# A change to a kernel

A Trainium2 kernel in Tile. Each change is traced through the code before it is run; then its result is given, and at the end why.

## The inputs

From the reference program:

~~~python
kernel_name = 'mk_conv_seq_d2_conv_nchw512_f4ee38'
~~~

The reference program's inputs, by name, type and shape:

~~~text
x: float32 [8, 512, 32, 32]
L0_conv_gn_weight: float32 [512]
L0_conv_gn_bias: float32 [512]
L0_conv_w_qkv: float32 [1536, 512]
L0_conv_b_qkv: float32 [1536]
L0_conv_w_proj: float32 [512, 512]
L0_conv_b_proj: float32 [512]
L1_conv_gamma: float32 [512]
L1_conv_beta: float32 [512]
L1_conv_q_w: float32 [512, 512]
L1_conv_q_b: float32 [512]
L1_conv_k_w: float32 [512, 512]
L1_conv_k_b: float32 [512]
L1_conv_v_w: float32 [512, 512]
L1_conv_v_b: float32 [512]
L1_conv_p_w: float32 [512, 512]
L1_conv_p_b: float32 [512]
~~~

## The kernel

This version passes the check below. Parts that the changes do not touch are left out, as marked.

~~~python
from contextlib import ExitStack
import concourse.bass as bass
import concourse.tile as tile
from concourse import mybir
from concourse.bass import ds, ts
from concourse.masks import make_identity
from concourse._compat import with_exitstack
F32 = mybir.dt.float32
I32 = mybir.dt.int32
AF = mybir.ActivationFunctionType
ALU = mybir.AluOpType
AX = mybir.AxisListType
P = 128
EPS = 1e-5
ORDER = (1, 5, 2, 6, 7, 3, 4)
NBIG = 35
RECIPROCALS_MIN, RECIPROCALS_MAX = 1e-20, 1e20
PARAMS = ["gn_w0", "gn_b0", "bq0", "bk0", "bv0", "bp0", "gn_w1", "gn_b1", "bq1", "bk1", "bv1", "bp1"]
@with_exitstack
def two_attention_blocks_kernel(
    ctx: ExitStack,
    tc: tile.TileContext,
# ... lines 23 to 27 left out
):
    nc = tc.nc
    B, C, T = x.shape
    KC = C // P
    HT = T // 2
    NS = T // P
    const = ctx.enter_context(tc.tile_pool(name="const", bufs=1))
    small = ctx.enter_context(tc.tile_pool(name="small", bufs=3))
    par = const.tile([P, 4 * len(PARAMS)], F32, name="par")
    nc.scalar.dma_start(par, params)
    gm = const.tile([P, 2, P], F32, name="gm")
    nc.scalar.dma_start(gm, gmat.rearrange("l p m -> p l m"))
    ones = const.tile([P, 1], F32, name="ones")
    nc.vector.memset(ones, 1.0)
    fold = const.tile([P, 32], F32, name="fold")
    mhalf = const.tile([P, KC], F32, name="mhalf")
    nc.vector.memset(mhalf, -0.5)
    def matmul(*args, **kw):
        tc.keep_in_program_order(nc.tensor.matmul(*args, **kw))
    def transpose(*args):
        tc.keep_in_program_order(nc.tensor.transpose(*args))
    def pcols(name):
        i = 4 * PARAMS.index(name)
        return par[:, i : i + 4]
    def pcol(name, c):
        return pcols(name)[:, c : c + 1]
    ubias = const.tile([P, KC], F32, name="ubias")
    obias = [const.tile([P, KC], F32, name=f"obias{i}") for i in range(2)]
    dram = ctx.enter_context(tc.tile_pool(name="dram", bufs=1, space=bass.MemoryType.DRAM))
    products = {n: dram.tile([C, C], F32, name=f"product_{n}") for n in "mz"}
    weights = {"q": w[0], "k": w[1], "v": w[2], "p": w[3], **products}
    class GroupNorm:
        def __init__(self, layer, uid, pinned=False, halves=False):
            self.layer, self.uid, self.pinned, self.halves = layer, uid, pinned, halves
            self.mv = small.tile([P, KC, 2], F32, tag="mv", name=f"mv_{uid}")
            self.st = [None] * KC
        def half_stats(self, c, half, xh):
            if self.st[c] is None:
                self.st[c] = small.tile([P, 2, 6], F32, tag="bnst", bufs=8, name=f"bnst_{self.uid}_{c}")
            stats = nc.vector.bn_stats(self.st[c][:, half, :], xh)
            if self.pinned:
                tc.keep_in_program_order(stats)
        def end_stats(self, c):
            nc.vector.bn_aggr(self.mv[:, c, :], self.st[c])
        def stats(self, c, xt):
            for i in range(2):
                self.half_stats(c, i, xt[:, ts(i, HT)])
            self.end_stats(c)
        def over_group(self, ps, rhs):
            for cols in (ts(0, 64), ts(1, 64)) if self.halves else (slice(0, P),):
                matmul(ps[cols, :], gm[:, self.layer, cols], rhs, start=True, stop=True)
        def group_mean(self, ps):
            mean, var = self.mv[:, :, 0], self.mv[:, :, 1]
            self.over_group(ps, mean)
            self.gmean = small.tile([P, KC], F32, tag="gmean", name=f"gmean_{self.uid}")
            nc.vector.tensor_copy(self.gmean, ps)
            d = small.tile([P, KC], F32, tag="d", name=f"d_{self.uid}")
            nc.vector.tensor_sub(d, mean, self.gmean)
            d2 = small.tile([P, KC], F32, tag="d2", name=f"d2_{self.uid}")
            nc.vector.tensor_mul(d2, d, d)
            self.dv = small.tile([P, KC], F32, tag="dv", name=f"dv_{self.uid}")
            nc.vector.tensor_add(self.dv, d2, var)
        def affine(self, ps):
            self.over_group(ps, self.dv)
            ve = small.tile([P, KC], F32, tag="ve", name=f"ve_{self.uid}")
            nc.vector.tensor_scalar(ve, ps, EPS, None, ALU.add)
            rstd = small.tile([P, KC], F32, tag="rstd", name=f"rstd_{self.uid}")
            nc.gpsimd.tensor_tensor(rstd, ve, mhalf, ALU.pow)
            self.s = small.tile([P, KC], F32, tag="s", bufs=4, name=f"s_{self.uid}")
            nc.gpsimd.tensor_tensor(self.s, rstd, pcols(f"gn_w{self.layer}"), ALU.mult)
            ms = small.tile([P, KC], F32, tag="ms", name=f"ms_{self.uid}")
            nc.gpsimd.tensor_tensor(ms, self.gmean, self.s, ALU.mult)
            self.b = small.tile([P, KC], F32, tag="b", bufs=4, name=f"b_{self.uid}")
            nc.gpsimd.tensor_tensor(self.b, pcols(f"gn_b{self.layer}"), ms, ALU.subtract)
        def apply(self, engine, dst, src, c):
            s, b = self.s[:, c : c + 1], self.b[:, c : c + 1]
            if engine is nc.scalar:
                tc.keep_in_program_order(nc.scalar.activation(dst, src, AF.Identity, bias=b, scale=s))
            else:
                engine.tensor_scalar(dst, src, s, b, ALU.mult, ALU.add)
    def left_sums(lo, hi, s124, add, sub):
        n = len(lo)
        s1, s2, s4 = ([f(j) for j in range(n)] for f in s124)
        a11, a21, a12, a22 = [l[0] for l in lo], [l[1] for l in lo], [h[0] for h in hi], [h[1] for h in hi]
        steps = [lambda j=j: add(s1[j], a21[j], a22[j]) for j in range(n)]
        steps += [lambda j=j: sub(s2[j], s1[j], a11[j]) for j in range(n)]
        steps += [lambda j=j: sub(a21[j], a11[j], a21[j]) for j in range(n)]
        steps += [lambda j=j: sub(s4[j], a12[j], s2[j]) for j in range(n)]
        return {1: a11, 2: a12, 3: s4, 4: a22, 5: s1, 6: s2, 7: a21}, steps
    def right_sums(lo, hi, t124, sub):
        n = len(lo)
        t1, t2, t4 = ([f(j) for j in range(n)] for f in t124)
        b11, b12, b21, b22 = [l[0] for l in lo], [l[1] for l in lo], [h[0] for h in hi], [h[1] for h in hi]
        steps = [lambda j=j: sub(t1[j], b12[j], b11[j]) for j in range(n)]
        steps += [lambda j=j: sub(t2[j], b22[j], t1[j]) for j in range(n)]
        steps += [lambda j=j: sub(b12[j], b22[j], b12[j]) for j in range(n)]
        steps += [lambda j=j: sub(t4[j], b21[j], t2[j]) for j in range(n)]
        return {1: b11, 2: b21, 3: b22, 4: t4, 5: t1, 6: t2, 7: b12}, steps
    def main_path(ctx):
        big = ctx.enter_context(tc.tile_pool(name="big", bufs=NBIG))
        wpool = ctx.enter_context(tc.tile_pool(name="wpool", bufs=3))
        upool = ctx.enter_context(tc.tile_pool(name="upool", bufs=1))
        rpool = ctx.enter_context(tc.tile_pool(name="rpool", bufs=2))
        stretches = B * (2 * KC + 1)
        all_rows = dram.tile([stretches, 2, 4, P], F32, name="all_rows")
        taken = []
        apool = ctx.enter_context(tc.tile_pool(name="kept", bufs=2, space=bass.MemoryType.DRAM))
        spool = ctx.enter_context(tc.tile_pool(name="spill", bufs=2, space=bass.MemoryType.DRAM))
        ps_acc = ctx.enter_context(tc.tile_pool(name="ps_acc", bufs=2, space=bass.MemoryType.PSUM))
        def big_tile(name, shape=(P, T)):
            return big.tile(list(shape), F32, tag="big", name=name)
        def pair_tile(name):
            return big_tile(name, (P, 2, HT))
        def acc_tile(name):
            return ps_acc.tile([P, HT], F32, tag="acc", name=name)
        ps_pools = []
        ps_stack = ctx.enter_context(ExitStack())
        def psum_pools(stage, bufs):
            finish()
            ps_stack.close()
            ps_pools[:] = [
                ps_stack.enter_context(
                    tc.tile_pool(name=f"ps_{stage}_{n}", bufs=bufs, space=bass.MemoryType.PSUM)
                ) for n in "abc"
            ]
        def load_x(b, c, what):
            t = big_tile(f"{what}_{b}_{c}")
            nc.sync.dma_start(t, x[b, c * P : (c + 1) * P, :])
            return t
        background = []
        def run_background(n):
            for _ in range(min(n, len(background))):
                background.pop(0)()
        def all_background():
            run_background(len(background))
        tail = []
        def finish():
            while tail:
                tail.pop(0)()
        def wino(uid, mm, done, middle=(6, 2, 5, 7), hooks=(), after=(), back=2, early=None):
# ... lines 168 to 170 left out
            def u_tile(what, i):
                return upool.tile([P, HT], F32, tag=f"{what}{i}", bufs=2 if what == "t" else 1, name=f"{what}{i}_{uid}")
            def upper(t, i, what):
                t[i] = u_tile(what, i)
                nc.vector.tensor_add(t[i], ps["b", i], t1[i])
            def step(p):
                n = bank[p]
                for i in range(2):
                    start = (n, i) not in ps
                    if start:
                        ps[n, i] = ps_pools["abc".index(n)].tile([P, HT], F32, tag="ps", name=f"ps{n}{i}_{uid}")
# ... lines 182 to 196 left out
                    elif p == 3:
                        done(i, 0, 1, ps["c", i], u2[i])
                run_background(back)
                for f in hooks.pop(0) if hooks else ():
                    f()
            step(1)
            finish()
            for p in middle:
                step(p)
            tail.extend([lambda: step(4), lambda: step(3), *after])
        pin = tc.keep_in_program_order
        wdram = {n: dram.tile([P, 7, 2, C // 2], F32, name=f"sums_{n}") for n in weights}
        def weight_factors(t):
            return {p: t[:, ORDER.index(p), :, :] for p in range(1, 8)}
        def prepare(n):
            t = wpool.tile([P, 7, 2, C // 2], F32, tag="w", name=f"prepare_{n}")
            half = lambda kh, mh: weights[n][ts(kh, C // 2), ts(mh, C // 2)].rearrange("(k p) m -> p k m", p=P)
            f = weight_factors(t)
            for p, kh, mh in ((1, 0, 0), (7, 0, 1), (4, 1, 1), (2, 1, 0)):
                load = nc.sync.dma_start(f[p], half(kh, mh))
                if n == "v":
                    tc.keep_in_program_order(load)
            _, steps = left_sums(
                [(f[1], f[7])], [(f[2], f[4])], (lambda j: f[5], lambda j: f[6], lambda j: f[3]),
                lambda *a: tc.keep_in_program_order(nc.vector.tensor_add(*a)),
                lambda *a: tc.keep_in_program_order(nc.vector.tensor_sub(*a)),
            )
            return t, steps
        def keep(n, t):
            return nc.sync.dma_start(wdram[n], t)
        wdram2 = {n: dram.tile([P, 7, 7, P], F32, name=f"sums2_{n}") for n in "qkmvpz"}
        def second_sums(n, t, engine, pin=lambda ins: ins, inside=True):
# ... lines 229 to 233 left out
            else:
                u = wpool.tile([P, 4, 7, P], F32, tag="w", name=f"prepare2_{n}")
                s1, s2, s3, s4 = (u[:, i, :, :] for i in range(4))
            f2 = (a11, a12, s4, a22, s1, s2, s3)
            def store():
                for j, f in enumerate(f2):
                    pin(nc.sync.dma_start(wdram2[n][:, :, j, :], f))
# ... lines 241 to 250 left out
        def keep2(n, t):
            for f in second_sums(n, t, nc.gpsimd, inside=False)[1]:
                f()
# ... lines 254 to 262 left out
        def load_weight(pin=lambda ins: ins):
            n = uses.pop(0) if uses else None
            if n is not None:
                t = wpool.tile([P, 7 * C], F32, tag="w", name=f"w_{n[0]}_{len(uses)}")
# ... lines 267 to 275 left out
        def weight_part(n):
            name, t = loaded.pop(0)
            assert name == n
            return t
        def weight(n):
            return weight_factors(weight_part(n))
        def image_factors(h, uid, sub=nc.vector.tensor_sub):
            tiles = [pair_tile(f"t{i}_{uid}") for i in (1, 2, 4)]
            halves = lambda t: (t[:, :HT], t[:, HT:])
            return right_sums(
                [halves(t) for t in h[:2]], [halves(t) for t in h[2:]],
                [lambda j, t=t: t[:, j, :] for t in tiles], sub,
            )
        def by_channel(wf, hf, uid, done, **kw):
            def mm(p, i, ps, start):
                for k in range(2):
                    matmul(ps, wf[p][:, k, ts(i, P)], hf[p][k], start=start and k == 0, stop=k == 1, skip_group_check=True)
            wino(uid, mm, done, **kw)
        def z_factors():
            t, steps = prepare("z")
            sums = second_sums("z", t, nc.vector, pin, False)[1]
            load = lambda: load_weight(pin)
            return {5: steps, 6: sums[:2], 8: sums[2:4], 12: [sums[4], load, load]}
        def biased(out, bias):
            def done(i, r, c, ps, u):
                oc = 2 * r + i
                dst = out[oc][:, ts(c, HT)]
                if u is None:
                    nc.scalar.activation(dst, ps, AF.Identity, bias=bias[:, oc : oc + 1])
                else:
                    nc.vector.scalar_tensor_tensor(dst, ps, bias[:, oc : oc + 1], u, ALU.add, ALU.add)
            return done
        def channel_tiles(name):
            return [big_tile(f"{name}_{c}") for c in range(KC)]
        def conv(wf, hf, bias, name, **kw):
            out = channel_tiles(name)
            by_channel(wf, hf, name, biased(out, bias), **kw)
            return out
        def inner_factors(hf, uid, pin=lambda ins: ins, engine=nc.gpsimd):
            f, steps = {}, []
            for p in ORDER:
                t = big_tile(f"inner{p}_{uid}", (P, 4, 2 * P))
                t1, t2, t3, t4 = (t[:, i, :] for i in range(4))
                b11, b12, b21, b22 = (hf[p][k][:, ts(i, 2 * P)] for k in range(2) for i in range(2))
                f[p] = {1: b11, 2: b21, 3: b22, 4: t4, 5: t1, 6: t2, 7: t3}
                def make(engine=engine, ops=((t1, b12, b11), (t2, b22, t1), (t3, b22, b12), (t4, b21, t2))):
                    for dst, x, y in ops:
                        pin(engine.tensor_tensor(dst, x, y, ALU.subtract))
                steps.append(make)
            return f, steps
        def query_factors(f, uid):
            t = big_tile(f"inner_{uid}", (P, 4, 2 * P))
            s1, s2, s3, s4 = (t[:, i, :] for i in range(4))
            a11, a21, a12, a22 = (f[k][:, ts(i, 2 * P)] for k in range(2) for i in range(2))
            for dst, x, y, op in (
                (s1, a21, a22, ALU.add), (s2, s1, a11, ALU.subtract), (s3, a11, a21, ALU.subtract),
                (s4, a12, s2, ALU.subtract),
            ):
                tc.keep_in_program_order(nc.gpsimd.tensor_tensor(dst, x, y, op))
            return {1: a11, 2: a12, 3: s4, 4: a22, 5: s1, 6: s2, 7: s3}
        def inner_steps(uid, parity, k, mm, add, y, x, extra, after7, final, early=(), defer=None, flush=None, between=(), order=None):
            ps, tmp = {}, {}
            def bank(n):
                ps[n] = ps_pools["abc".index(n)].tile([P, 2, 2 * P], F32, tag="ps", name=f"ps{n}_{uid}")[:, :k, :]
            def keep_tmp(what, tag):
                tmp[what] = upool.tile([P, 2, 2 * P], F32, tag=f"{tag}{parity}", name=f"{what}_{uid}")[:, :k, :]
                return tmp[what]
            def put(dst, n, at):
                if x is None:
                    (d,) = dst
                    nc.scalar.copy(d, ps[n])
                else:
                    add(dst, ps[n], x(*at))
# ... lines 349 to 386 left out
            def run():
                if order is None:
                    step(1)
                    finish()
                    steps = [6, 5, *between, 2, 7] if between else [6, 2, 5, 7]
                else:
                    three, four, *rest = tail
                    tail.clear()
                    steps = [{-3: three, -4: four}.get(j, j) for j in order] + rest
                for g in early:
                    g()
                for j in steps:
                    j() if callable(j) else step(j)
                for g in after7:
# ... lines 401 to 404 left out
        def conv2(n, f, bias, name, hooks=(), after=(), by_tokens=False, alone=False, own=None):
            out = channel_tiles(name)
            hooks = list(hooks)
            def blocks(places, r, cc):
                if len(places) == 2 and places[0][0] == places[1][0] and places[0][1] < places[1][1]:
                    t = out[2 * places[0][0] + r].rearrange("p (c q n) -> p c q n", c=2, q=2)
                    return [t[:, :, cc, :]]
                return [
                    out[2 * i + r].rearrange("p (c q n) -> p c q n", c=2, q=2)[:, c : c + 1, cc, :] for i, c in places
                ]
            def add(dst, ps, x, parts=None):
                n = max(len(dst), len(x))
                pin = (lambda ins: ins) if parts is None or 0 in parts else tc.keep_in_program_order
                for i in range(n) if parts is None else parts:
                    d = dst[i] if len(dst) == n else dst[0][:, i : i + 1, :]
                    psi = ps[:, i : i + 1, :] if n > 1 else ps
                    xi = x[i] if len(x) == n else x[0][:, i : i + 1, :]
                    if isinstance(d, tuple):
                        d, oc = d
                        nc.vector.scalar_tensor_tensor(d, psi, bias[:, oc : oc + 1], xi, ALU.add, ALU.add)
                    else:
                        pin(nc.vector.tensor_add(d, psi, xi))
            def more(dst, x, y, r, cc):
                (d,), (x,), (y,) = (blocks([at], r, cc) for at in (dst, x, y))
                nc.gpsimd.tensor_tensor(d, x, y, ALU.add)
            def biased_half(i, c):
                if bias is not None:
                    for r in range(2):
                        oc = 2 * i + r
                        t = out[oc][:, ts(c, HT)]
                        tc.keep_in_program_order(nc.scalar.activation(t, t, AF.Identity, bias=bias[:, oc : oc + 1]))
            def pair(s, products, y, x, final, **kw):
                def written(r, cc):
                    to = blocks(y, r, cc)
                    if s < 3 or bias is None:
                        return to
                    return [(t, 2 * i + r) for t, (i, _) in zip(to, y)]
                def weight_of(i, j):
                    if own:
                        return own(products[i], j)
                    return weights2[s // 2][:, (0, 2, 0, 1)[s] + i, j - 1, :]
                def mm(ps, j, start):
                    for i, p in enumerate(products):
                        wt = weight_of(i, j)
                        if not by_tokens:
                            matmul(ps[:, i, :], wt, f[p][j], start=start and i == 0, stop=True, skip_group_check=True)
                            continue
                        for h in range(2):
                            matmul(
                                ps[:, i, ts(h, P)], f[p][j][:, ts(h, P)], wt,
                                start=start and (i, h) == (0, 0), stop=True, skip_group_check=True,
                            )
                def extra(r, cc, read, done):
                    if products == (7,):
                        if read:
                            more((0, 1), (0, 1), (1, 1), r, cc)
                        if done:
                            more((1, 1), (1, 0), (1, 1), r, cc)
# ... lines 463 to 473 left out
            if not own:
                weights2.append(weight_part((n, 1)))
            ahead, end = pair(
                3, (3, 4), [(0, 1), (1, 0)], [(0, 1), (1, 0)], [*load, *after],
                order=(-3, 6, 5, -4, 7, 2) if alone else (-3, 6, -4, 2, 5, 7),
            )
            pair(
                2, (7,), [(1, 0)], [(0, 1)], [lambda: biased_half(1, 1)], flush=second, between=[lambda: ahead(1)],
            )[1]()
            end()
            return out
        def fold_keys(total, red, t):
            tc.keep_in_program_order(
                nc.vector.tensor_reduce(
                    red[:, ts(t, 32)], total.rearrange("p j (c b) -> p (j c) b", b=32), AX.X, ALU.add, apply_transpose=True
                )
            )
        def fold_tile(uid):
            return small.tile([P, 64], F32, tag="red", name=f"red_{uid}")
        def reciprocals(red, n, uid, across, queue):
# ... lines 494 to 497 left out
            recs = small.tile([64, 32], F32, tag="recs", name=f"recs_{uid}")[: 32 * n]
# ... lines 499 to 505 left out
            else:
                r = rpool.tile([P, 2, HT], F32, tag="r", bufs=1, name=f"r_{uid}")[:, :n]
# ... lines 508 to 511 left out
        def attention0(b, q, k, v, a, extra, store=None):
            n = 0
            scaled, behind, waiting, folded = [], [], [], 0
            for hp in range(KC):
                for tb in (0, 1) if hp < KC - 1 or store else (1, 0):
# ... lines 517 to 519 left out
                    for s in range(NS):
                        sc = ps_pools[(0, 2, 1)[n % 3]].tile([P, 2, HT], F32, tag="sc", name=f"sc_{uid}_{s}")
# ... lines 522 to 568 left out
                    def scale(hp=hp, dst=dst, red=red, n=folded, uid=uid, direct=direct, engine=engine, scaled=scaled):
                        r = reciprocals(red, n, uid, False, nc.scalar if direct else nc.sync)
                        scaled.append(lambda: tc.keep_in_program_order(engine.tensor_tensor(dst, dst, r, ALU.mult)))
                        if store:
                            scaled.append(lambda: store(hp))
# ... lines 574 to 582 left out
            return scaled, behind
        def scores1(f, gf, gsteps, first, uid, stats):
            scale = C**-0.5
            e = {(c, cc, r): pair_tile(f"e_{uid}_{c}{cc}{r}") for r in range(2) for c in range(2) for cc in range(2)}
            total = pair_tile(f"sum_{uid}")
            g2 = {1: first}
            def factors(p):
                g2[p] = query_factors(gf[p], f"{p}_{uid}")
            def blocks(at, r, cc):
                return [e[at[1], cc, at[0]][:, :, ts(r, 2 * P)]]
            def add(dst, ps, x):
                nc.vector.tensor_add(dst[0], ps, x[0])
            def more(dst, x, y, r, cc):
                tc.keep_in_program_order(
                    nc.gpsimd.tensor_tensor(blocks(dst, r, cc)[0], blocks(x, r, cc)[0], blocks(y, r, cc)[0], ALU.add)
                )
            def exps(r, c):
                for cc in (1, 0):
                    nc.scalar.activation(e[c, cc, r], e[c, cc, r], AF.Exp, scale=scale)
            def add_up(r, c):
                engine = nc.gpsimd if r == c else nc.vector
                on = lambda *a: lambda: tc.keep_in_program_order(engine.tensor_tensor(*a, ALU.add))
                dst, terms = total[:, r, :], [e[c, cc, r][:, i, :] for cc in range(2) for i in range(2)]
                if r == c:
                    return [on(dst, *terms[:2]), *(on(dst, dst, t) for t in terms[2:])]
                return [on(dst, dst, t) for t in terms]
            def product(s, p, y, x, before, small, after7=(), final=()):
                def mm(ps, j, start):
                    for i in range(2):
                        matmul(
                            ps[:, i, :], f[p][j][:, ts(i, P)], g2[p][j], start=start and i == 0, stop=True, skip_group_check=True
                        )
                def extra(r, cc, read, written):
                    if p == 6 and written:
                        more((0, 1), (1, 0), (1, 1), r, cc)
                    if p == 7 and written:
                        more((1, 1), (1, 0), (1, 1), r, cc)
# ... lines 620 to 623 left out
                run()
            product(0, 1, (1, 0), None, [2], stats[:3] + gsteps[:2])
            product(1, 2, (0, 0), (1, 0), [5], gsteps[2:4], (), [lambda: exps(0, 0)])
            product(2, 5, (1, 1), None, [6, 4], gsteps[4:] + stats[3:5])
            product(3, 6, (1, 0), (1, 0), [7, 3], [])
            product(4, 7, (1, 0), (1, 0), [], stats[5:7])
# ... lines 630 to 636 left out
            on = lambda *a: lambda: tc.keep_in_program_order(nc.gpsimd.tensor_tensor(*a))
            steps = [
                on(dst[cc], x[cc], y[cc], op) for dst, x, y, op in (
                    (b12, b22, b12, ALU.subtract), (t2, b12, b11, ALU.add), (t1, b22, t2, ALU.subtract),
# ... lines 641 to 643 left out
            fs = {1: b11, 2: b21, 3: b22, 4: t4, 5: t1, 6: t2, 7: b12}
            return total, {p: [x[:, i, :] for x in fs[p] for i in range(2)] for p in fs}, steps
        def values1(b, zf, ef, state, xt, uid, hooks):
            last = b == B - 1
            def mm(p, i, ps, start):
                cut = 2 if last and (p, i) == (3, 1) else 1
                for part in range(cut):
                    cols = ts(part, HT // cut)
                    for k in range(4):
                        matmul(
                            ps[:, cols], zf[p][i][:, ts(k, P)], ef[p][k][:, cols],
                            start=start and k == 0, stop=k == 3, skip_group_check=True,
                        )
            def added(xh, o, oc, pin=lambda ins: ins):
                pin(nc.vector.scalar_tensor_tensor(xh, o, obias[1][:, oc : oc + 1], xh, ALU.add, ALU.add))
            def early(i, u):
                xh = xt[i][:, ts(1, HT)]
                nc.vector.tensor_mul(u, u, state["r"][:, 1, :])
                added(xh, u, i)
            def done(i, row, c, ps, u):
# ... lines 664 to 680 left out
                nc.sync.dma_start(dst, xh)
            wino(f"av_{uid}", mm, done, middle=(2, 5, 6, 7), hooks=hooks, back=4, early=early if last else None)
        def norm_hooks(norm, uid):
            return [
                [], [all_background], [lambda: norm.group_mean(acc_tile(f"gmean_{uid}")[:, :KC])],
                [lambda: norm.affine(acc_tile(f"gvar_{uid}")[:, :KC])],
            ]
        def by_head(v):
            return lambda s, head: v[head // 2][:, s * P + head % 2 * 64 : s * P + head % 2 * 64 + 64]
        def raw(n, i):
            ts_ = [pair_tile(f"raw{n}_{h}") for h in range(2)]
            for kc in range(KC):
                nc.sync.dma_start(ts_[kc // 2][:, kc % 2, :], w[i, ts(kc, P), :])
            return [ts_[kc // 2][:, kc % 2, :] for kc in range(KC)]
        def ps_tile(n, name):
            return acc_tile(name) if n == "acc" else ps_pools["abc".index(n)].tile([P, HT], F32, tag="ps", name=name)
        def spread(f, n):
            for i in range(n):
                f(i, nc.scalar.copy if i % 2 else nc.vector.tensor_copy)
        ident = []
        def natural(wt, nm, banks, cut=1):
            ts_ = [pair_tile(f"nat{nm}_{h}") for h in range(2)]
            t = [ts_[o // 2][:, o % 2, :] for o in range(KC)]
            pt = [ps_tile(banks[o // 2], f"tr_w{nm}_{o}") for o in range(KC)]
            for kc in range(KC):
                for o in range(KC):
                    transpose(pt[o][:, ts(kc, P)], wt[kc][:, ts(o, P)], ident[0])
            for h in range(cut):
                spread(lambda o, copy: tc.keep_in_program_order(copy(t[o][:, ts(h, C // cut)], pt[o][:, ts(h, C // cut)])), KC)
            return t
        def product(lhs, rhs, nm, hooks=(), banks="aaaa", defer=False):
            hooks = dict(hooks)
            ts_ = [pair_tile(f"prod{nm}_{h}") for h in range(2)]
            def part(ic):
                ps = ps_tile(banks[ic], f"ps_w{nm}_{ic}")
                for kc in range(KC):
                    matmul(ps, lhs[kc][:, ts(ic, P)], rhs[kc], start=(kc == 0), stop=(kc == KC - 1))
                    if ic * KC + kc in hooks:
                        hooks[ic * KC + kc]()
                nc.scalar.copy(ts_[ic // 2][:, ic % 2, :], ps)
                if ic % 2:
                    nc.sync.dma_start(
                        products[nm][ts(ic // 2, C // 2), :].rearrange("(kc p) o -> p kc o", p=P), ts_[ic // 2]
                    )
            for ic in range(KC - defer):
                part(ic)
            if defer:
                tail.append(lambda: part(KC - 1))
        def bias_products(lhs):
            n = len(lhs)
            ps = ps_tile("c", "ps_bias")
            for kc in range(KC):
                for i, (m, vec) in enumerate(lhs):
                    matmul(ps[32 * i : 32 * i + 1, :], pcol(vec, kc), m[kc], start=(kc == 0), stop=(kc == KC - 1))
            row = big_tile("bias_rows")
            rows = dram.tile([n, C], F32, name="bias_rows_dram")
            for i in range(n):
                nc.vector.tensor_copy(row[32 * i : 32 * i + 1, :C], ps[32 * i : 32 * i + 1, :])
            nc.sync.dma_start(rows, row[0 : 32 * n : 32, :C])
            cols = const.tile([P, n, KC], F32, name="bias_cols")
            for i in range(n):
                nc.sync.dma_start(cols[:, i, :], rows[i].rearrange("(c p) -> p c", p=P))
            return [cols[:, i, :] for i in range(n)]
        def prologue():
            ident.append(rpool.tile([P, P], F32, tag="ident", bufs=1, name="ident"))
            make_identity(nc, ident[0])
            nc.vector.tensor_reduce(fold, ident[0].rearrange("p (g b) -> p b g", g=4), AX.X, ALU.add)
            raw_k = raw("k", 5)
            raw_q = raw("q", 4)
            h0 = [load_x(0, c, "h0") for c in range(KC)]
            first = {n: prepare(n) for n in "qk"}
            raw_v, raw_p0, raw_p = raw("v", 6), raw("p0", 3), raw("p", 7)
            first["v"] = prepare("v")
            wk = natural(raw_k, "k", ("a", "b"))
            wq = natural(raw_q, "q", ("c", "acc"), 2)
            norm = GroupNorm(0, "0_0", pinned=True)
            for c in range(KC):
                norm.stats(c, h0[c])
            hf, steps = image_factors(h0, "h0_0")
            def normed():
                norm.affine(acc_tile("gvar_0_0")[:, :KC])
                for c in range(KC):
                    norm.apply(nc.scalar if c % 2 else nc.gpsimd, h0[c], h0[c], c)
            product(
                wq, wk, "m", {7: lambda: norm.group_mean(acc_tile("gmean_0_0")[:, :KC]), 9: normed},
            )
            inner, ih = inner_factors(hf, "h0_0", tc.keep_in_program_order)
            ahead = list(first["q"][1])
            background.extend([*steps[:2], ahead[0], steps[2], steps[3], ahead[1], *steps[4:6], ahead[2], *steps[6:], ahead[3]])
            background.extend([*first["k"][1], ih[6], *ih[:6]])
            q = conv(weight_factors(first["q"][0]), hf, pcols("bq0"), "q0_0", middle=(2, 5, 6, 7), back=4)
            finish()
            all_background()
            wv = natural(raw_v, "v", ("a", "acc"))
            _, q_sums = second_sums("q", first["q"][0], nc.vector)
            for f in q_sums:
                f()
            wk2, k_sums = second_sums("k", first["k"][0], nc.vector)
            for f in k_sums[:4]:
                f()
            bias = bias_products([(wk, "bq1"), (raw_p, "bv1"), (raw_p0, "bv0")])
            norm1, x1, made = GroupNorm(0, "0_1", halves=True), [load_x(1, c, "x1") for c in range(KC)], {}
            for f in (k_sums[4], *first["v"][1]):
                f()
            for c in range(KC):
                norm1.stats(c, x1[c])
            product(wv, raw_p, "z", banks="bbbc", defer=True)
            def ready(n):
                made[n] = prepare(n)
            def sum_up(n):
                for f in made[n][1]:
                    f()
            wv2, v_sums = second_sums("v", first["v"][0], nc.gpsimd)
            k = conv2(
                "k", inner, None, "k0_0",
                [v_sums, [lambda: ready("m")], [], [lambda: sum_up("m")]], own=wk2,
            )
            m_sums = second_sums("m", made["m"][0], nc.gpsimd)[1]
            v = conv2(
                "v", inner, None, "v0_0", [m_sums, [], [], []], by_tokens=True, own=wv2,
            )
            p0, p0_steps = prepare("p")
            load = lambda: load_weight(pin)
            p_sums = second_sums("p", p0, nc.vector, pin, False)[1]
            _, _, mean, affine = norm_hooks(norm1, "0_1")
            later = {
                0: mean, 1: [*affine, *p0_steps, lambda: pin(keep("p", p0))], 2: p_sums[:1], 4: [p_sums[1], load],
                6: p_sums[2:3], 8: p_sums[3:4], 12: [
                    p_sums[4], load, load,
                    lambda: pin(nc.vector.tensor_copy(ubias, bias[0])),
                    lambda: pin(nc.vector.tensor_add(obias[1], bias[1], pcols("bp1"))),
                    lambda: pin(nc.vector.tensor_add(obias[0], bias[2], pcols("bp0"))),
                ],
            }
            return by_head(v), q, k, norm1, later
        psum_pools("first", 2)
        v, q, k, norm0, later = prologue()
        spills = {}
        def load_again(b, c, what):
            t = big_tile(f"{what}_{b}_{c}")
            nc.sync.dma_start(t, spills[b][c])
            return t
        def begun(load, norm, b, what):
            t = [None] * KC
            def start(c):
                t[c] = load(b, c, what)
            return (
                t, [lambda c=c: start(c) for c in range(KC)],
                [lambda c=c: norm.apply(nc.scalar, t[c], t[c], c) for c in range(KC)],
            )
        here = lambda *t: tc.keep_in_program_order(nc.vector.tensor_sub(*t))
        def factors_ahead(h, loads, applies, uid):
            made, hooks = {}, [[] for _ in range(5)]
            def begin():
                for f in loads:
                    f()
                hf, t = image_factors(h, uid, here)
                made["inner"], inner = inner_factors(hf, uid)
                hooks[1] += applies[:1]
                hooks[2] += [applies[1], inner[0], *t[:2]]
                hooks[3] += [*applies[2:], inner[1], *t[2:]]
                hooks[4] += [*inner[2:4], lambda: background.extend(inner[4:])]
            hooks[0].append(begin)
            return hooks, made
        def projection(b, af, xt, hooks=()):
            norm = GroupNorm(1, f"1_{b}", pinned=b > 0)
            stats, rest = [], []
            def residual(i, r, c, ps, u):
                oc = 2 * r + i
                xh = xt[oc][:, ts(c, HT)]
                tc.keep_in_program_order(
                    nc.vector.scalar_tensor_tensor(xh, ps, obias[0][:, oc : oc + 1], xh, ALU.add, ALU.add)
                )
                if (r, c) == (1, 1):
                    rest.append(lambda: tc.keep_in_program_order(nc.vector.tensor_add(xh, xh, u)))
                elif u is not None:
                    nc.vector.tensor_add(xh, xh, u)
                stats.append(lambda: norm.half_stats(oc, c, xh))
                if c == 1 - r:
                    stats.append(lambda: norm.end_stats(oc))
            def add_rest():
                for f in rest:
                    f()
            def store():
                spills[b] = spool.tile([KC, P, T], F32, tag="spill", name=f"spill_{b}")
                for c in range(KC):
                    nc.sync.dma_start(spills[b][c], xt[c])
            by_channel(
                weight("p"), af, f"p_{b}", residual, middle=(5, 6, 7, 2), hooks=[[], [], hooks, [], [add_rest]],
                after=[load_weight, store],
            )
            return norm, stats
        def projection2(b, inner, hooks):
            norm = GroupNorm(1, f"1_{b}", halves=True)
            y = conv2("p", inner, obias[0], f"p_{b}", hooks, alone=True)
            xt = [load_x(b, c, "x") for c in range(KC)]
            def residual(c):
                nc.gpsimd.tensor_tensor(xt[c], xt[c], y[c], ALU.add)
            def store():
                spills[b] = spool.tile([KC, P, T], F32, tag="spill", name=f"spill_{b}")
                for c in range(KC):
                    nc.sync.dma_start(spills[b][c], xt[c])
            stats = [lambda c=c: norm.stats(c, xt[c]) for c in range(KC)]
            applies = [lambda c=c: norm.apply(nc.scalar, xt[c], xt[c], c) for c in range(KC)]
            _, _, (mean,), (affine,) = norm_hooks(norm, f"1_{b}")
            return xt, {
                0: [lambda c=c: residual(c) for c in range(KC)], 1: [*stats, store], 3: [mean], 4: [affine], 7: applies[:2], 9: applies[2:],
            }
        def values(b, f, hooks=()):
            norm = None
            if b + 1 < B:
                norm = GroupNorm(0, f"0_{b + 1}", pinned=b == 1)
                if b == 1:
                    xs = []
                    hooks = [*hooks, *([[]] * (4 - len(hooks)))]
                    hooks[0] = [*hooks[0], lambda: xs.extend(load_x(2, c, "ahead") for c in range(KC))]
                    for i in range(2):
                        hooks[i + 2] = [*hooks[i + 2], *(lambda c=c: norm.stats(c, xs[c]) for c in (2 * i, 2 * i + 1))]
                else:
                    for c in range(KC):
                        background.append(lambda c=c: norm.stats(c, load_x(b + 1, c, "ahead")))
            v = conv2("v", f, None, f"v0_{b}", hooks, by_tokens=True)
            return by_head(v), norm
        def keys_and_queries(b, f, norm, loads, factors, q_hooks):
            mean, affine = [], []
            if norm:
                mean.append(lambda: norm.group_mean(acc_tile(f"gmean_0_{b + 1}")[:, :KC]))
                affine.append(lambda: norm.affine(acc_tile(f"gvar_0_{b + 1}")[:, :KC]))
            k = conv2("k", f, None, f"k0_{b}", [[all_background, *mean], loads, affine, factors])
            q = conv2("q", f, pcols("bq0"), f"q0_{b}", q_hooks)
            return q, k
        def layer1_scores(b, inner, hooks=()):
            g = conv2("m", inner, ubias, f"g1_{b}", hooks)
            stiles = [pair_tile(f"sg{i}_{b}") for i in (1, 2, 4)]
            halves = lambda t: (t[:, :HT], t[:, HT:])
            gf, gsteps = left_sums(
                [halves(t) for t in g[:2]], [halves(t) for t in g[2:]], [lambda j, t=t: t[:, j, :] for t in stiles],
                lambda *a: tc.keep_in_program_order(nc.vector.tensor_add(*a)),
                lambda *a: tc.keep_in_program_order(nc.vector.tensor_sub(*a)),
            )
            return gf, gsteps
        def layer1_rest(b, inner, gf, gsteps, stats, hooks, ahead):
            first = query_factors(gf[1], f"1_1_{b}")
            total, ef, esteps = scores1(inner, gf, gsteps, first, f"1_{b}", stats)
            state, red = {}, fold_tile(f"1_{b}")
            def sums():
                state["r"] = reciprocals(red, 1, f"1_{b}", True, nc.sync)
            z = conv2(
                "z", inner, None, f"z1_{b}", [hooks[0], [*hooks[1], *esteps[:2]], hooks[2], [*hooks[3], *esteps[2:]]],
                after=[lambda: [f() for f in zsteps[:4]], lambda: background.extend(zsteps[4:])], by_tokens=True,
            )
            all_background()
            fold_keys(total, red, 0)
            tail.insert(0, sums)
            xt = [load_again(b, c, "x") for c in range(KC)]
            stiles = [pair_tile(f"sz{i}_{b}") for i in (1, 2, 4)]
            halves = lambda i, h: (z[i][:, ts(h, HT)], z[2 + i][:, ts(h, HT)])
            zf, zsteps = left_sums(
                [halves(i, 0) for i in range(2)], [halves(i, 1) for i in range(2)],
                [lambda j, t=t: t[:, j, :] for t in stiles],
                lambda *a: tc.keep_in_program_order(nc.vector.tensor_add(*a)),
                lambda *a: tc.keep_in_program_order(nc.vector.tensor_sub(*a)),
            )
            values1(b, zf, ef, state, xt, f"1_{b}", ahead)
        x1, plan = None, {}
        for b in range(B):
            extra = [[] for _ in range(2 * 2 * KC)]
            for i, fs in later.items():
                extra[i] += fs
            later = {}
            last = b + 1 == B
            if b > 0:
                h, uid = x1, f"h1_{b - 1}"
            else:
                h, loads, applies = begun(load_x, norm0, 1, "h0")
                uid = "h0_1"
                for f in loads:
                    f()
                plan = {2 * c + 3: [f] for c, f in enumerate(applies)}
            for i, fs in [*plan.items(), *(z_factors().items() if b == 1 else ())]:
                extra[i] += fs
            a = channel_tiles(f"a0_{b}")
            hf, t = image_factors(h, uid, here)
            inner, ih = inner_factors(hf, uid, tc.keep_in_program_order)
            V = nc.vector
            af, steps = image_factors(a, f"a_{b}", here)
            if last:
                plan = {9: t[:2], 11: t[2:4], 13: [*t[4:6], *steps[:2]], 15: [*t[6:], *steps[2:4]]}
            else:
                plan = {
                    9: [*t[:2], lambda: ih[0](V)], 11: [*t[2:4], lambda: ih[1](V), lambda: ih[3](V)],
                    13: [lambda: ih[2](V)], 15: t[4:],
                }
            for i, fs in plan.items():
                extra[i] += fs
            psum_pools(f"attention_{b}", 1)
            if last:
                scaled, behind = attention0(b, q, k, v, a, extra)
                psum_pools(f"products_{b}", 2)
                tail.extend([*behind, lambda: [f() for f in steps[4:7]]])
                xt = [load_x(b, c, "x") for c in range(KC)]
                for f in ih:
                    f()
                norm1, stats = projection(b, af, xt, [lambda: [f() for f in scaled], steps[7]])
                gf, gsteps = layer1_scores(b - 1, inner)
                _, _, mean, affine = norm_hooks(norm1, f"1_{b}")
                h, loads, applies = begun(load_again, norm1, b, "h1")
                ahead = [loads, *([f] for f in applies)]
                layer1_rest(b - 1, inner, gf, gsteps, stats, [mean, affine, [], []], ahead)
                break
            kept = apool.tile([KC, P, T], F32, tag="kept", name=f"kept_{b}")
            scaled, behind = attention0(b, q, k, v, a, extra, lambda hp: nc.sync.dma_start(kept[hp], a[hp]))
            for f in ih[4:]:
                f()
            psum_pools(f"products_{b}", 2)
            tail.extend(behind)
            if b > 0:
                gf, gsteps = layer1_scores(b - 1, inner)
                h, loads, applies = begun(load_x, norm0, b + 1, "h0")
                ahead, made = factors_ahead(h, loads, applies, f"h0_{b + 1}")
                ahead[0][:0], ahead[3][:0] = scaled[:1], scaled[1:]
                layer1_rest(b - 1, inner, gf, gsteps, [], [[]] * 4, ahead)
                v, norm0 = values(b + 1, made["inner"])
                inner = made["inner"]
            else:
                v, norm0 = values(1, inner, [[], [], [], [lambda: [f() for f in scaled]]])
            again = [None] * KC
            def load_a(c):
                again[c] = big_tile(f"again_{b}_{c}")
                nc.sync.dma_start(again[c], kept[c])
            inner_a = {}
            def factors_of_a():
                af, t = image_factors(again, f"a_{b}")
                f, ia = inner_factors(af, f"a_{b}", tc.keep_in_program_order)
                inner_a.update(f)
                for f in (*t[:2], ia[0]):
                    f()
                q_hooks[0] += [ia[1], *t[2:4], ia[2]]
                q_hooks[1] += [ia[3], *t[4:6]]
                q_hooks[3] += [ia[4]]
                p_hooks[0] += [*t[6:], ia[5], ia[6]]
            q_hooks, p_hooks = ([[] for _ in range(4)] for _ in range(2))
            q, k = keys_and_queries(
                b + 1, inner, norm0, [lambda c=c: load_a(c) for c in range(KC)], [factors_of_a], q_hooks
            )
            x1, plan = projection2(b, inner_a, p_hooks)
        hf, steps = image_factors(h, f"h1_{B - 1}")
        inner, sums2 = inner_factors(hf, f"h1_{B - 1}")
        for f in steps + sums2:
            f()
        gf, gsteps = layer1_scores(B - 1, inner)
        layer1_rest(B - 1, inner, gf, gsteps, [], [[]] * 4, ())
        finish()
        assert len(taken) == stretches
        every = big_tile("every_row", (P, stretches * 8))
        nc.sync.dma_start(every, all_rows.rearrange("s j i n -> (s j i n)").rearrange("(p m) -> p m", p=P))
        good = small.tile([P, 2], F32, tag="good", name="good")
        for i, (op, limit, within) in enumerate(
            ((ALU.min, RECIPROCALS_MIN, ALU.is_ge), (ALU.add, RECIPROCALS_MAX, ALU.is_le))
        ):
            extreme = small.tile([P, 1], F32, tag="extreme", name=f"extreme{i}")
            nc.vector.tensor_reduce(extreme, every, AX.X, op)
            nc.vector.tensor_scalar(good[:, i : i + 1], extreme, limit, None, within)
        both = small.tile([P, 1], F32, tag="both", name="both")
        nc.vector.tensor_mul(both, good[:, 0:1], good[:, 1:2])
        ps = acc_tile("ps_good")
        matmul(ps[0:1, 0:1], both, ones, start=True, stop=True)
        nc.vector.tensor_scalar(flag, ps[0:1, 0:1], -1.0, float(P), ALU.mult, ALU.add)
    def general_path(b, ctx):
        imgs = ctx.enter_context(tc.tile_pool(name="gimg", bufs=1))
        qkpool = ctx.enter_context(tc.tile_pool(name="gqka", bufs=1))
        work = ctx.enter_context(tc.tile_pool(name="gwork", bufs=2))
        ps_sc = ctx.enter_context(tc.tile_pool(name="gps_sc", bufs=2, space=bass.MemoryType.PSUM))
        ps_acc = ctx.enter_context(tc.tile_pool(name="gps_acc", bufs=2, space=bass.MemoryType.PSUM))
        wpool = ctx.enter_context(tc.tile_pool(name="gw", bufs=2))
        ident = qkpool.tile([P, P], F32, tag="ident", name="g_ident")
        make_identity(nc, ident)
        def weight(n):
            t = wpool.tile([P, KC, C], F32, tag="w", name=f"g_w_{n}")
            nc.sync.dma_start(t, weights[n].rearrange("(kc p) o -> p kc o", p=P))
            return t
        def acc_tile(name):
            return ps_acc.tile([P, HT], F32, tag="acc", name=name)
        def normed(layer, xt):
            norm = GroupNorm(layer, f"general_{layer}")
            for c in range(KC):
                norm.stats(c, xt[c])
            norm.group_mean(acc_tile(f"g_gmean_{layer}")[:, :KC])
            norm.affine(acc_tile(f"g_gvar_{layer}")[:, :KC])
            h = [imgs.tile([P, T], F32, tag=f"h{c}", name=f"g_h{layer}_{c}") for c in range(KC)]
            for c in range(KC):
                norm.apply(nc.vector, h[c], xt[c], c)
            return h
        def by_channel(wt, h, biases, name):
            t = [qkpool.tile([P, T], F32, tag=f"{name}{oc}", name=f"g_{name}_{oc}") for oc in range(KC)]
            for oc in range(KC):
                for th in range(2):
                    ps = acc_tile(f"g_ps_{name}_{oc}_{th}")
                    for kc in range(KC):
                        nc.tensor.matmul(
                            ps, wt[:, kc, ts(oc, P)], h[kc][:, ts(th, HT)], start=(kc == 0), stop=(kc == KC - 1)
                        )
                    nc.vector.tensor_scalar(t[oc][:, ts(th, HT)], ps, biases[:, oc : oc + 1], None, ALU.add)
            return t
        def by_token(wt, h, name):
            t = qkpool.tile([P, NS, C], F32, tag="v", name=f"g_{name}")
            for s in range(NS):
                ps = acc_tile(f"g_ps_{name}_{s}")
                for kc in range(KC):
                    nc.tensor.matmul(ps, h[kc][:, ts(s, P)], wt[:, kc, :], start=(kc == 0), stop=(kc == KC - 1))
                nc.vector.tensor_copy(t[:, s, :], ps)
            return t
        def softmax_transposed(score, scale, uid):
            sc = ps_sc.tile([P, T], F32, tag="sc", name=f"g_sc_{uid}")
            for sh in range(2):
                score(sc[:, ts(sh, HT)], sh)
            top = work.tile([P, 1], F32, tag="top", name=f"g_top_{uid}")
            nc.vector.tensor_reduce(top, sc, AX.X, ALU.max)
            ntop = work.tile([P, 1], F32, tag="ntop", name=f"g_ntop_{uid}")
            nc.vector.tensor_scalar(ntop, top, -scale, None, ALU.mult)
            e = work.tile([P, T], F32, tag="e", name=f"g_e_{uid}")
            rsum = work.tile([P, 1], F32, tag="rsum", name=f"g_rsum_{uid}")
            nc.scalar.activation(e, sc, AF.Exp, bias=ntop, scale=scale, accum_out=rsum)
            rinv = work.tile([P, 1], F32, tag="rinv", name=f"g_rinv_{uid}")
            nc.vector.reciprocal(rinv, rsum)
            nc.vector.tensor_scalar(e, e, rinv, None, ALU.mult)
            eT = work.tile([P, NS, P], F32, tag="eT", name=f"g_eT_{uid}")
            for g in range(NS // 4):
                pt = acc_tile(f"g_tr_{uid}_{g}")
                for j in range(4):
                    nc.tensor.transpose(pt[:, ts(j, P)], e[:, ts(4 * g + j, P)], ident)
                nc.vector.tensor_copy(eT[:, ts(g, 4), :], pt.rearrange("p (a b) -> p a b", a=4))
            return eT
        xt = [imgs.tile([P, T], F32, tag=f"x{c}", name=f"g_x_{c}") for c in range(KC)]
        for c in range(KC):
            nc.sync.dma_start(xt[c], x[ds(b, 1), c * P : (c + 1) * P, :].rearrange("b p t -> (b p) t"))
        h = normed(0, xt)
        q = by_channel(weight("q"), h, pcols("bq0"), "q")
        k = by_channel(weight("k"), h, pcols("bk0"), "k")
        v = by_token(weight("v"), h, "v0")
        a = [qkpool.tile([P, T], F32, tag=f"a{c}", name=f"g_a_{c}") for c in range(KC)]
# ... lines 1122 to 1126 left out
                    def score(dst, sh, rows=rows):
                        nc.tensor.matmul(dst, q[hp][rows, ts(t, P)], k[hp][rows, ts(sh, HT)], start=True, stop=True)
# ... lines 1129 to 1149 left out
            def score(dst, sh):
                for kc in range(KC):
                    nc.tensor.matmul(
                        dst, g[kc][:, ts(t, P)], h[kc][:, ts(sh, HT)], start=(kc == 0), stop=(kc == KC - 1)
                    )
# ... lines 1155 to 1165 left out
    flag = const.tile([1, 1], I32, name="flag")
# ... lines 1167 to 1172 left out
def kernel(**inputs):
# ... lines 1174 to 1177 left out
    B, C, H, W = x.shape
    NH, KC = 8, C // P
# ... lines 1180 to 1200 left out
    args = [nc.dram_tensor(n, a.shape, mybir.dt.from_np(a.dtype), kind="ExternalInput").ap() for n, a in arrays.items()]
    args.append(nc.dram_tensor("out", (B, C, H * W), F32, kind="ExternalOutput").ap())
# ... lines 1203 to 1207 left out
~~~

## The check

Each version is built for the chip and then run in the instruction-level simulator with its race detector on. The run must end, and the outputs must be finite and agree with the reference within bounds. A version can fail by a data race, a semaphore race, a deadlock, NaN or inf, wrong values, a read of memory that it has not written, or a refusal by the build. The simulator fills memory that was never written with NaN and refuses most reads of bytes that still belong to an earlier tile. Tile gives a tile its slot at its first write; tiles of one tag take their slots in the order in which the code first writes them, while other ready work may be reordered; a deadlock over slots is found when the kernel is built.

## Change 1, to the kernel above

~~~diff
--- before.py
+++ after.py
@@ -768,7 +768,7 @@
             ahead = list(first["q"][1])
             background.extend([*steps[:2], ahead[0], steps[2], steps[3], ahead[1], *steps[4:6], ahead[2], *steps[6:], ahead[3]])
             background.extend([*first["k"][1], ih[6], *ih[:6]])
-            q = conv(weight_factors(first["q"][0]), hf, pcols("bq0"), "q0_0", middle=(2, 5, 6, 7), back=4)
+            q = conv(weight_factors(first["q"][0]), hf, pcols("bq0"), "q0_0", middle=(2, 5, 6, 7), back=6)
             finish()
             all_background()
             wv = natural(raw_v, "v", ("a", "acc"))
@@ -985,7 +985,7 @@
                 gf, gsteps = layer1_scores(b - 1, inner)
                 _, _, mean, affine = norm_hooks(norm1, f"1_{b}")
                 h, loads, applies = begun(load_again, norm1, b, "h1")
-                ahead = [loads, *([f] for f in applies)]
+                ahead, made = factors_ahead(h, loads, applies, f"h1_{b}")
                 layer1_rest(b - 1, inner, gf, gsteps, stats, [mean, affine, [], []], ahead)
                 break
             kept = apool.tile([KC, P, T], F32, tag="kept", name=f"kept_{b}")
@@ -1024,10 +1024,7 @@
                 b + 1, inner, norm0, [lambda c=c: load_a(c) for c in range(KC)], [factors_of_a], q_hooks
             )
             x1, plan = projection2(b, inner_a, p_hooks)
-        hf, steps = image_factors(h, f"h1_{B - 1}")
-        inner, sums2 = inner_factors(hf, f"h1_{B - 1}")
-        for f in steps + sums2:
-            f()
+        inner = made["inner"]
         gf, gsteps = layer1_scores(B - 1, inner)
         layer1_rest(B - 1, inner, gf, gsteps, [], [[]] * 4, ())
         finish()
~~~

### Trace

1. The hunks.
- Hunk 1: the prologue `conv` for `q0_0` pops 6 background steps per product instead of 4. It touches the order of the sums into `hf`, the `w` tiles of q and k, and the `inner` tiles of tag `big`.
- Hunk 2: on the last image, `ahead` comes from `factors_ahead(h, loads, applies, f"h1_{b}")`. It touches the `values1` hooks, 3 pair tiles and 7 inner tiles of tag `big` (`NBIG = 35`), and `background`.
- Hunk 3: the Strassen sums after the loop are removed, and `inner = made["inner"]`.

2. Hunk 1, the queue. `steps` has 2 each of t1, t2, b12, t4. `ahead` is s1, s2, a21, s4. The first list is: t1a, t1b, s1, t2a, t2b, s2, b12a, b12b, a21, t4a, t4b, s4 (12). Then come 4 k sums, `ih[6]` and `ih[0..5]`, 23 in all. The products run 1, 2, 5, 6, 7, then 4, 3, and `run_background(back)` follows each product's matmuls.

3. Is a factor read before it is written, or overwritten early? With back=6:
- After p1, items 1-6 run: t1, s1, t2, s2.
- After p2, items 7-12 run: b12, a21, t4, s4.
- After p5, the k sums, `ih[6]` and `ih[0]` run.
- After p6, `ih[1..5]` run.

p5 needs t1 and s1, p6 needs t2 and s2, p7 needs the new b12 and a21, and p4 and p3 need t4 and s4. All are traced earlier. `sub(b12, b22, b12)` still follows t1 (`b12 - b11`), and `sub(a21, a11, a21)` still follows `add(s1, a21, a22)`. p1 and p2 read b11, b21, a11 and a12, which no sum overwrites. The list order is unchanged, so `ih` sees finished factors. Hunk 1 closes on values.

4. Hunk 2, the hooks. `wino` pops one hook list after each product. `values1` uses `middle=(2, 5, 6, 7)`, so there are 5 products before the tail and 5 lists. The `_ = range(5)` hooks are inner lists that `+=` extends in place, so a copy of the outer list in the unprinted lines would still see them. `begin` runs after p1 and sets `made["inner"]` inside `layer1_rest`, before `break`. Hunk 3 therefore reads the new dictionary, since `made` is rebound on the last trip.

5. Order of the new work. `ORDER = (1, 5, 2, 6, 7, 3, 4)`, so `inner[i]` reads hf[1], hf[5], hf[2], hf[6], hf[7], hf[3], hf[4].
- hooks[1]: apply 0.
- hooks[2]: apply 1, then `inner[0]` (b11 = h0, h1 low halves, both normed), then t1 (h0, h1).
- hooks[3]: apply 2 and 3, then `inner[1]` (t1, written), then t2, b12, t4.
- hooks[4]: `inner[2]` (b21, normed), `inner[3]` (t2), and `inner[4:]` queued.

`applies` need `norm1.s` and `norm1.b`. `affine` is `hooks[1]` of the `z` `conv2`, earlier in `layer1_rest`, as before. Each read has its writer ahead of it.

6. The three queued steps, for p = 7, 3, 4. The removed block ran every step directly, and now these three rest on `background`. `finish()` is first called inside the next `conv2("m", inner, ...)`, after its first step. It runs tail `step(4)` and `step(3)` of `values1`, each ending in `run_background(4)`. By the end of `step(4)` all three are drained. `zsteps[4:]` were popped by p1's `run_background(4)`, so nothing is ahead of them. Does `conv2` reach p = 7, 3 or 4 before that? The printed pairs show s=2 is (7,) and s=3 is (3, 4). The `finish()` in `run` with `order is None` belongs to an earlier pair. The same `made["inner"]` goes to `values(b + 1, ...)`, also a `conv2`, on middle images. The pairs s=0 and s=1 are in lines left out. With 7, 3 and 4 assigned to s=2 and s=3, they take 1, 2, 5 and 6, whose inner tiles hooks[2..4] wrote.

7. Last-image specifics. `early` and `cut = 2` depend on `b == B - 1` inside `values1`. The changed call passes `b - 1`, so neither applies. `load_again(b, c, "h1")` reads `spills[b]`, stored by `projection`'s `after=[load_weight, store]`, which the earlier `finish()` drains. The loads stay at hooks[0]. The norm writes `h` in place, while the residual uses separate `load_again(b, c, "x")` tiles.

8. Slots of `big` during `values1(B-2)`:
- e 8, total 1, z 4, xt 4, sz 3 and h 4 make 24.
- New: t1, t2, t4 (3) and inner 1, 5, 2, 6 by hooks[4] make 31.
- inner 7, 3 and 4 after `step(4)` make 34 if nothing were freed.

The `esteps` temporaries are in lines left out. The old `inner` and its `x1` are last read by the `z` `conv2` tail, drained after p1. `total` is freed after `fold_keys`. The factors of p2, p5, p6 and p7 free as those products end. Any wait is on matmuls that do not depend on the new tiles. The `g1` outputs of `conv2("m")` come on top, after p7 has freed its operands. The count stays near but within 35.

9. Engine neighbours. The `here` subs are pinned on VectorE among the `done` work. The applies are pinned on ScalarE. Neither feeds a `values1` product, so no cycle forms unless a slot stalls. Operands are SBUF fp32 on GpSimd, which is legal. Tile names `t{i}_h1_{b}` match the removed ones.

10. Forecast. No printed line gives a read before its write. The riskiest new access is `conv2("m")` reading inner 7, 3 and 4, whose steps are all drained by the end of tail `step(4)`. The residual risk is a slot deadlock on `big` found at build. A pass is expected.

Verdict before the run: it passes the check (chance of passing: 77 in 100).

### Result

The version passed the check.

## Why change 1 passed

A near version deadlocked:

~~~text
DeadlockException: Deadlock detected!
Tile h1_7_3_16528 (needed by I-16529, InstDMACopy from kernel.py::821) is waiting for a slot of tag 'big' of pool 'big' (bufs=35); all of that tag's slots are held by e_1_6_001_16020, e_1_6_011_16021, e_1_6_101_16022, e_1_6_111_16023, h1_7_0_16522, h1_7_1_16524, h1_7_2_16526, inner1_h1_6_15088, inner2_h1_6_15090, inner3_h1_6_15093, inner4_h1_6_15094, inner5_h1_6_15089, inner6_h1_6_15091, inner7_h1_6_15092, t1_1_6_0_16284, t1_1_6_1_16285, t1_h1_6_15085, t2_1_6_0_16286, t2_1_6_1_16287, t2_h1_6_15086, t4_1_6_0_16288, t4_1_6_1_16289, t4_h1_6_15087, x_6_0_15073, x_6_0_16497, x_6_1_15075, x_6_1_1649 [cut]
[cut]
~~~

From that version to this one:

~~~diff
--- before.py
+++ after.py
@@ -1025,5 +1025,6 @@
             )
             x1, plan = projection2(b, inner_a, p_hooks)
-        gf, gsteps = layer1_scores(B - 1, made["inner"])
+        inner = made["inner"]
+        gf, gsteps = layer1_scores(B - 1, inner)
         layer1_rest(B - 1, inner, gf, gsteps, [], [[]] * 4, ())
         finish()
~~~

The tight place is tag `big` (`bufs=35`) during `values1` for the last but one image. A slot returns only after the tile's last traced reader has run (read from the code and the message).

`inner = made["inner"]` rebinds `inner`, so the final `layer1_rest(B - 1, inner, ...)` reads the `h1_7` factors. The old ones are then last read by the `z` `conv2` and are released. In the passing kernel, `inner, sums2 = inner_factors(...)` did the rebinding.

The near version gave `made["inner"]` only to `layer1_scores`, so the last `layer1_rest` still read the `h1_6` factors. That held 14 tiles to the end: `inner1_h1_6` to `inner7_h1_6`, `t1_h1_6`, `t2_h1_6`, `t4_h1_6` and four `x_6` tiles.

The message lists 4 `e`, 3 `h1_7`, 7 inner, 6 `t*_1_6_*` and 3 `t*_h1_6`, which makes 23. Eight `x_6` (`x_6_0` appears twice) and four `z` tiles likely complete the 35, as the list is cut. `h1_7_3` finds no slot. The `sz` tiles, absent from the list, likely wait behind it, so the remaining products free nothing. Tile found this while building, so no program resulted.

The stale `inner` would also give wrong values (not run). With the line, that point needs about 35 - 14 + 1 = 22 slots.

On a chip. No chip run of this version is shown, and a pass in the simulator leaves that open.

The trace in hindsight. Step 8 decided it: the old `inner` and `x1` are "last read by the `z` `conv2` tail", which holds because hunk 3 rebinds `inner` (step 4).

Step 8, "make 34 if nothing were freed", is false. The message shows six more tiles, `t1_1_6_0` to `t4_1_6_1`, so 24, 31 and 34 become 30, 37 and 40. Only releases keep the count within 35, so "near but within 35" was a guess. The build settles it. Step 8's claim that the factors of p7 free as that product ends is also false for `z[2]` and `z[3]`: `zf[7]` is their low half and `zf[4]` their high half, so both tiles stay until tail `step(4)`.

Step 6, "popped by p1's `run_background(4)`", is false. `zsteps[4:]` is queued in `finish()` after `step(1)`, and p2 pops it. The conclusion stands.

Step 6's pairs s=0 and s=1 rested on left-out lines, and the pass closes that doubt.

To carry over. When a change removes a block that rebound a name holding tiles of a nearly full tag, check that every later call gets the new tiles. A stale reader extends the old tiles' lives, so recount the slots at the next allocations, helper temporaries included.
